# A change to a kernel

A Trainium2 kernel in Tile for eight cores. Each change is traced through the code before it is run; then its result is given, and at the end why.

## The inputs

From the reference program:

~~~python
kernel_name = 'mk_recurrent_d2_jaxref_r8_7eacc9'
~~~

The reference program's inputs, by name, type and shape, before any split over the cores:

~~~text
L0_attn_x: bfloat16 [4, 512, 128]
L0_attn_Wq: bfloat16 [128, 128]
L0_attn_Wk: bfloat16 [128, 128]
L0_attn_Wv: bfloat16 [128, 128]
L0_attn_Wo: bfloat16 [128, 128]
L0_attn_bo: bfloat16 [128]
L0_attn_wk_comp: bfloat16 [16]
L0_attn_wv_comp: bfloat16 [16]
L0_attn_pe: bfloat16 [16, 128]
L0_attn_Wg: bfloat16 [128, 3]
L0_attn_bg: bfloat16 [3]
L0_ffn_W1: bfloat16 [8, 128, 512]
L0_ffn_b1: bfloat16 [8, 512]
L0_ffn_W2: bfloat16 [8, 512, 128]
L0_ffn_b2: bfloat16 [8, 128]
L0_ffn_Wr: bfloat16 [128, 8]
L0_ffn_br: bfloat16 [8]
L1_attn_ln_w: bfloat16 [128]
L1_attn_ln_b: bfloat16 [128]
L1_attn_W_qkv: bfloat16 [128, 384]
L1_attn_b_qkv: bfloat16 [384]
L1_attn_W_proj: bfloat16 [128, 128]
L1_attn_b_proj: bfloat16 [128]
L1_ffn_gate_w: bfloat16 [128, 8]
L1_ffn_gate_b: bfloat16 [8]
L1_ffn_w1: bfloat16 [8, 128, 512]
L1_ffn_b1: bfloat16 [8, 512]
L1_ffn_w2: bfloat16 [8, 512, 128]
L1_ffn_b2: bfloat16 [8, 128]
~~~

## The kernel

This version passes the check below. Parts that the changes do not touch are left out, as marked.

~~~python
import functools
import ml_dtypes
import numpy as np
import concourse.bass as bass
import concourse.tile as tile
from concourse import mybir
from concourse.libnrt import (
    PhysicalAddress,
    get_dma_mask_from_physical,
    logical_to_physical_core_id,
)
F32 = mybir.dt.float32
BF = mybir.dt.bfloat16
# ... lines 14 to 16 left out
AX = mybir.AxisListType
BIG = 1.0e30
# ... lines 19 to 24 stand in the diff
    return np.ascontiguousarray(a.astype(ml_dtypes.bfloat16))
@functools.cache
def _tables():
# ... lines 28 to 78 stand in the diff
    return arm.logical % 8, phys
def _target(arm, rank):
    me, phys = _ranks(arm)
    pa = PhysicalAddress.from_phys(phys[rank], node_id=arm.node_id_4)
    return dict(
        pid=pa.pnc,
        routing_id=pa.rid,
        dma_engine_mask=get_dma_mask_from_physical(int(arm) % 128, phys[rank]),
    )
def kernel(tc, ins, outs):
# ... lines 89 to 105 stand in the diff
            return sb.tile(list(shape), dt, name=f"{name or 't'}_{cnt[0]}")
# ... lines 107 to 112 stand in the diff
        def mm(o, l, r, start, stop, chk=False):
# ... lines 114 to 231 stand in the diff
            bt = T([128, 1], F32, name + "b")
            v.memset(bt[:], bias)
            sc.activation(l[:], var, AF.Ln, scale=scale, bias=bt[:])
            r = T([128, rows], F32, name)
            sc.activation(r[:], l[:], AF.Exp, scale=sgn)
            return r, l
        W3s = T([128, 256], BF, "W3s")
        w3p = W3[:, 0:256].rearrange("p (a two) -> p a two", two=2)
# ... lines 240 to 250 stand in the diff
        v.tensor_copy(RT[:, :, 64:72], wblk[:, 1, :].unsqueeze(1).to_broadcast([128, 4, 8]))
        v.tensor_tensor(
            RT[:, :, 0:64].rearrange("p t (f b) -> p t f b", f=8),
            trig.unsqueeze(3).to_broadcast([128, 4, 8, 8]),
# ... lines 255 to 283 stand in the diff
        v.tensor_copy(glg[:], lgp[:, :, 0:3])
        m8 = T([128, 2, 8], F32, "m8")
# ... lines 286 to 288 left out
        v.tensor_tensor(rmask[:], sr[:], m8[:, :, 1:2].to_broadcast([128, 2, 8]), ALU.is_ge)
        rd = T([128, 2, 8], F32, "rd")
        v.tensor_tensor(rd[:], sr[:], m8[:, :, 0:1].to_broadcast([128, 2, 8]), ALU.subtract)
        rex = T([128, 2, 8], F32, "rex")
        sc.activation(rex[:], rd[:], AF.Exp)
        v.tensor_tensor(rex[:], rex[:], rmask[:], ALU.mult)
# ... lines 295 to 313 stand in the diff
                xnT[:, 256:512].unsqueeze(1).to_broadcast([128, 2, 256]),
                ALU.mult,
            )
        y0 = ACC([128, 2, 128])
        hT = T([128, 8, 4, 256], BF, "hT0")
        w1, w2 = W1s[0], W2s[0]
# ... lines 320 to 329 stand in the diff
                    mm(hp[:, k, :], b1v[:, e, :, c], rwT[:], False, True)
                sc.activation(hT[:, e, 2 * c2 : 2 * c2 + 2, :], hp[:], AF.Relu)
        def ffn0_down(e):
            for c in range(4):
                for t in range(2):
                    mm(
                        y0[:, t, :],
                        hT[:, e, c, 128 * t : 128 * t + 128],
                        w2[:, e, c, :],
                        False,
                        e == 7 and c == 3,
                    )
# ... lines 342 to 351 left out
        kT = T([128, 512], BF, "kT")
        v.tensor_tensor(kT[:], qk_s[:, 0, :], qk_s[:, 1, :], ALU.add)
        q12 = T([128, 2, 256], BF, "q12")
        v.tensor_tensor(q12[:, 0, :], qp[:, 0, :], Ct[:, 256:512], ALU.mult)
        v.tensor_tensor(q12[:, 1, :], qp[:, 1, :], St[:, 256:512], ALU.mult)
        qT = T([128, 256], BF, "qT")
        v.tensor_tensor(qT[:], q12[:, 0, :], q12[:, 1, :], ALU.add)
        qbd = T([128, 8, 4, 32], BF, "qbd")
        v.tensor_tensor(
            qbd[:],
            qT[:].rearrange("p (j q) -> p j q", j=8).unsqueeze(2).to_broadcast([128, 8, 4, 32]),
            hm.unsqueeze(1).unsqueeze(3).to_broadcast([128, 8, 4, 32]),
# ... lines 364 to 373 stand in the diff
            G[:],
# ... lines 375 to 382 stand in the diff
        mm(Up[:], W3[:, 128:256], G[:, 0:4, :, :], True, False)
        mm(Up[:], W3s[:, 128:256], G[:, 4:8, :, :], False, True)
        Uq = PS([128, 4])
        mm(Uq[:], W3[:, 0:128], Gqs[:, 0:4], True, False)
        mm(Uq[:], W3s[:, 0:128], Gqs[:, 4:8], False, True)
        Um = T([128, 4, 32], F32, "Um")
        v.tensor_tensor(Um[:], Up[:], fm.unsqueeze(2).to_broadcast([128, 4, 32]), ALU.mult)
        Uqm = T([128, 4], F32, "Uqm")
        v.tensor_tensor(Uqm[:], Uq[:], fm, ALU.mult)
        ckf = T([128, 32], F32, "ckf")
        v.reduce_sum(ckf[:], Um[:].rearrange("p f n -> p n f"), axis=AX.X)
# ... lines 394 to 397 left out
        kcs = T([128, 48], BF, "kcs")
        v.tensor_scalar(kcs[:, 0:32], ckf[:], pecs[:], None, ALU.add)
        impp = PS([128, 32])
        mm(impp[:], qsb[:].to_broadcast([128, 128]), kcs[:, 0:32], True, True)
# ... lines 402 to 404 left out
        v.max(im8[:], imps[:])
        ix8 = T([128, 8], U32, "ix8")
# ... lines 407 to 440 stand in the diff
                j = 4 * hh + k
                mm(vp[:, k, :], xnT[:, 224 + 32 * j : 288 + 32 * j], W3[:, 256:384], True, True)
            sc.activation(
                Vw[:, 4 * hh : 4 * hh + 4, :, 0:8],
                vp[:].rearrange("p j (h d) -> p j h d", h=16),
# ... lines 446 to 456 stand in the diff
        v.reduce_max(gmx[:], glg[:], axis=AX.X)
        v.tensor_tensor(glg[:], glg[:], gmx[:].unsqueeze(2).to_broadcast([128, 2, 3]), ALU.subtract)
        gex = T([128, 2, 3], F32, "gex")
        sc.activation(gex[:], glg[:], AF.Exp)
        gsm = T([128, 2], F32, "gsm")
        v.reduce_sum(gsm[:], gex[:], axis=AX.X)
        v.reciprocal(gsm[:], gsm[:])
        gat = T([128, 2, 3], F32, "gat")
        v.tensor_tensor(gat[:], gex[:], gsm[:].unsqueeze(2).to_broadcast([128, 2, 3]), ALU.mult)
        oT = T([128, 256], BF, "oT")
        PTs = []
        def l0_rows(t):
            R = T([128, 4, 4, 7], F32, "R")
            for i in range(4):
                P = slice(32 * i, 32 * i + 32)
                rp = PS([128, 4, 112])
                mm(rp[:], rep[P, :], msk2[P, 4 * t : 4 * t + 4, :], True, False)
                for k in range(4):
                    j = 4 * t + k
                    qa = qbd[P, j].rearrange("p c q -> p (c q)")
                    mm(rp[:, k, 0:64], qa, kT[P, 224 + 32 * j : 288 + 32 * j], False, False)
                    mm(rp[:, k, 64:112], qa, kcs[P, :], False, k == 3)
                v.tensor_reduce(
                    R[:, i, :, :], rp[:].rearrange("p j (s k) -> p j s k", k=16), AX.X, ALU.max
                )
            M3 = T([128, 4, 4, 3], F32, "M3")
            v.tensor_reduce(M3[:, :, :, 0:1], R[:, :, :, 0:4], AX.X, ALU.max)
            v.tensor_reduce(M3[:, :, :, 1:2], R[:, :, :, 4:6], AX.X, ALU.max)
            v.tensor_copy(M3[:, :, :, 2:3], R[:, :, :, 6:7])
            v.tensor_scalar(
                negm0[t][:, :, 0:12],
                M3[:].rearrange("p i j s -> p i (j s)"),
                -0.1 * BIG,
                -1.0,
                ALU.max,
                ALU.mult,
            )
            nTp = PS([128, 128], BF)
            te.transpose(nTp[:], negm0[t][:].rearrange("p i r -> p (i r)"), ident)
            nT = T([128, 128], BF, "nT")
            v.tensor_copy(nT[:], nTp[:])
            return nT
        def l0_exp(t, nT):
# ... lines 500 to 506 stand in the diff
                    mm(tp[:, k, :], msk2[P, j, :], rep[P, :], k == 0, False)
                    mm(tp[:, k, :], Aseg[P, k, :], nT[P, :], False, False)
                    mm(tp[0:64, k, :], kT[P, 224 + 32 * j : 288 + 32 * j], qa, False, False)
                    mm(tp[64:112, k, :], kcs[P, :], qa, False, k == 3)
                sc.activation(
                    PT[:, i, :, :, :],
                    tp[:].rearrange("p j (c q) -> p j c q", c=4),
                    AF.Exp,
                    scale=SCALE,
# ... lines 516 to 522 stand in the diff
                    h = 4 * i + c
                    for k in range(4):
                        j = 4 * t + k
                        Q = slice(32 * k, 32 * k + 32)
                        te.matmul(
                            ow[Q, h, :], PT[0:64, i, k, c, :], Vw[:, j, h, :], start=True, stop=True,
                            skip_group_check=True, tile_position=(0, 32 * k),
                        )
                        te.matmul(
                            ocs[Q, h, :], PT[64:112, i, k, c, :], Vcs[64:112, h, :], start=True, stop=True,
# ... lines 533 to 546 left out
            v.tensor_tensor(
                o3[:, 2], ow[:, :, 0:8], den[:, 2].unsqueeze(2).to_broadcast([128, 16, 8]), ALU.mult
# ... lines 549 to 551 left out
            v.tensor_tensor(o01[:], fl[:, 0], fl[:, 1], ALU.add)
            v.tensor_tensor(o01[:], o01[:], fl[:, 2], ALU.add)
            oTp = PS([128, 128], BF)
            te.transpose(oTp[:], o01[:], ident)
# ... lines 556 to 562 stand in the diff
            yc = T([128, 2, 128], F32, name + "y")
            v.tensor_scalar(yc[:], src, -40.0, None, ALU.max)
            sc.activation(e1[:], yc[:], AF.Exp, scale=-1.0)
            sc.activation(e1[:], e1[:], AF.Ln, bias=1.0)
            sc.activation(e1[:], e1[:], AF.Exp, scale=-1.0)
# ... lines 568 to 591 stand in the diff
            v.bn_stats(st6[:], x1[:, t, :])
            v.bn_aggr(mv1[:, t, :], st6[:])
        rs, lrs = rsqrt(mv1[:, :, 1], 2, scale=1.0 + EPS, bias=EPS * EPS, name="rs1")
        rstd1, _ = rsqrt(mv1[:, :, 1], 2, name="rstd1")
        irs = T([128, 2], F32, "irs")
        sc.activation(irs[:], lrs[:], AF.Exp, scale=0.5)
        ir2 = T([128, 2], F32, "ir2")
        v.tensor_tensor(ir2[:], irs[:], rstd1[:], ALU.mult)
# ... lines 600 to 610 left out
        for arm in tc.SwitchCoreId([mybir.EngineType.Pool], n=256):
            me, _ = _ranks(arm)
            cc.remote_dma(zoth[:], zT[:], remote_sem=cc.sems[0], **_target(arm, me ^ 1))
            cc.wait_inc(cc.sems[0], 16, acquire=[zoth[:]])
# ... lines 615 to 617 left out
        v.tensor_scalar(Wl[:], Wqkv[:], lnw32[:], None, ALU.mult)
        bcp = PS([128, 2])
        for k in range(2):
            mm(bcp[:, k : k + 1], Wqkv[:, 128 * k : 128 * k + 128], lnwb[:, 1:2], True, True)
        bcol = T([128, 2], F32, "bcol")
# ... lines 623 to 630 stand in the diff
        lg = T([128, 2, 8], F32, "lg")
        for t in range(2):
            v.scalar_tensor_tensor(lg[:, t, :], lp[:, t, :], ir2[:, t : t + 1], gb[:], ALU.mult, ALU.add)
# ... lines 634 to 639 left out
        v.tensor_tensor(ld[:], lg[:], n8[:, :, 0:1].to_broadcast([128, 2, 8]), ALU.subtract)
# ... lines 641 to 658 left out
        v.tensor_tensor(
            oh[:],
            iota8.unsqueeze(1).to_broadcast([128, 2, 8]),
            dif[:].unsqueeze(2).to_broadcast([128, 2, 8]),
            ALU.is_equal,
        )
        v.tensor_copy(wpad[:, :, 32:40], oh[:])
        v.tensor_tensor(lsum[:], lsum[:], ir2[:], ALU.mult)
        v.tensor_tensor(lex[:], lex[:], oh[:], ALU.mult)
# ... lines 668 to 679 stand in the diff
        v.tensor_scalar(q1[:], qp1[:], bcol[:, 0:1], None, ALU.add)
        qb1 = T([128, 4, 256], BF, "qb1")
        v.tensor_tensor(
            qb1[:],
            q1[:].unsqueeze(1).to_broadcast([128, 4, 256]),
            hm.unsqueeze(2).to_broadcast([128, 4, 256]),
# ... lines 686 to 709 stand in the diff
                zT[:].unsqueeze(1).to_broadcast([128, 2, 256]),
                ALU.mult,
# ... lines 712 to 738 stand in the diff
                        hT1[:, c, 128 * t : 128 * t + 128],
                        w2[:, 4 * eh : 4 * eh + 4, c, :],
# ... lines 741 to 743 left out
                v.tensor_tensor(
                    ys[:, t, 4 * eh : 4 * eh + 4, :],
                    yp[:],
                    oh[:, t, 4 * eh : 4 * eh + 4].unsqueeze(2).to_broadcast([128, 4, 128]),
# ... lines 748 to 793 stand in the diff
            v.tensor_tensor(
                on[:].rearrange("p (h d) -> p h d", h=16),
                o[:, :, 0:8],
                rc[:].unsqueeze(2).to_broadcast([128, 16, 8]),
                ALU.mult,
            )
            oTp = PS([128, 128], BF)
            te.transpose(oTp[:], on[:], ident)
            oT1 = T([128, 128], BF, "oT1")
# ... lines 803 to 823 stand in the diff
~~~

## The check

Each version is built for the chip and then run in the instruction-level simulator with its race detector on. The run must end, and the outputs must be finite and agree with the reference within bounds. A version can fail by a data race, a semaphore race, a deadlock, NaN or inf, wrong values, a read of memory that it has not written, or a refusal by the build. The simulator fills memory that was never written with NaN and refuses most reads of bytes that still belong to an earlier tile. Tile gives a tile its slot at its first write; tiles of one tag take their slots in the order in which the code first writes them, while other ready work may be reordered; a deadlock over slots is found when the kernel is built. The race detector takes semaphore waits and drains, with what follows from them, as order. Queue order serves between TensorE's matmuls and transposes, except in the row-tile case below; on another engine it does not order a compute instruction's write after an earlier compute instruction's read, whatever the distance. It also counts as data races, when nothing orders them, two engines on one PSUM bank and 32-partition quadrant, reads included; two matmuls from different row tiles of one tiling mode into one bank and quadrant; and two Pool instructions in which different Q7 cores both read or both write the same 16 partitions, the cores being counted from each operand's start partition. A wait on an engine's compute instruction covers its earlier compute instructions. Most reads of SBUF or PSUM bytes last written under another tensor's name are refused, padding included.

## Change 1, to the kernel above

~~~diff
--- before.py
+++ after.py
@@ -19,6 +19,7 @@
 SCALE = float(1.0 / np.sqrt(8.0))
 EPS = 1e-5
 GROUPS = [list(range(8))]
+ACT_SET = 6
 def input_shard_spec():
     return {"L0_attn_x": (("core_a", "core_b"), None, None)}
 def _bf(a):
@@ -28,51 +29,52 @@
     inv = 1.0 / 10000.0 ** (np.arange(4, dtype=np.float32) * 2.0 / 8)
     d = np.arange(128)
     f_of_d = (d % 8) // 2
-    cs, trig, mask, stab = [], [], [], []
+    cs, mask, stab = [], [], []
     for half in range(2):
         pos = np.concatenate([(1 - half) * 256 + np.arange(256), half * 256 + np.arange(256)])
         ang = pos[:, None].astype(np.float32) * inv[None, :]
         C, S = np.cos(ang), np.sin(ang)
         cs.append(np.concatenate([C.T[f_of_d], S.T[f_of_d]], axis=1))
-        tg = np.concatenate([C, S], axis=1).reshape(4, 128, 8).transpose(1, 0, 2)
-        trig.append(tg.reshape(128, 32))
         r = np.arange(32)[:, None]
-        mk = np.zeros((32, 8, 112), np.float32)
+        mk = np.zeros((32, 8, 96), np.float32)
         kk = np.arange(64)[None, :]
-        n = np.arange(32)
-        act = np.where(n < 16, (1 - half) * 16 + n, half * 16 + n - 16)[None, :]
+        n = np.arange(32)[None, :]
         for j in range(8):
             ok = (kk <= r + 32) & (kk > r)
             if half == 0 and j == 0:
                 ok = ok & (kk >= 32)
-            mk[:, j, 0:64] = np.where(ok, 0.0, -BIG)
+            mk[:, j, 0:64] = ~ok
             s = half * 256 + 32 * j + r
-            mk[:, j, 64:96] = np.where((act + 1) * 16 <= s, 0.0, -BIG)
-        mask.append(np.tile(mk.reshape(32, 896), (4, 1)))
-        st = half * 256 + 32 * np.arange(8)[None, :] + (np.arange(128) % 32)[:, None]
-        stab.append(np.concatenate([st, np.full((128, 1), 16.0 * half)], axis=1))
-    half_bf = np.stack([np.concatenate([cs[h], trig[h], mask[h]], axis=1) for h in range(2)])
-    half_f32 = np.stack(stab).astype(np.float32)
+            mk[:, j, 64:96] = (n + 1) * 16 > s
+        mask.append(np.tile(mk.reshape(32, 768), (4, 1)))
+        stab.append(half * 256 + 32 * np.arange(8)[None, :] + (d % 32)[:, None])
+    ang = np.arange(512)[:, None].astype(np.float32) * inv[None, :]
+    trig = np.concatenate([np.cos(ang), np.sin(ang)], axis=1).reshape(4, 128, 8).transpose(1, 0, 2)
     ident = np.eye(128, dtype=np.float32)
     rep = np.zeros((128, 128), np.float32)
     for i in range(4):
         for c in range(4):
-            rep[32 * i + np.arange(32), 32 * c + np.arange(32)] = 1
+            rep[32 * i + np.arange(32), 32 * c + np.arange(32)] = -BIG
     A = np.zeros((128, 4, 112), np.float32)
     for i in range(4):
         for j in range(4):
             A[32 * i + 3 * j + 0, j, 0:64] = 1
             A[32 * i + 3 * j + 1, j, 64:96] = 1
             A[32 * i + 3 * j + 2, j, 96:112] = 1
-    hm = (((d % 32) // 8)[:, None] == np.arange(4)[None, :]).astype(np.float32)
-    fm = (f_of_d[:, None] == np.arange(4)[None, :]).astype(np.float32)
+    c4 = np.arange(4)[None, :]
+    hm = (((d % 32) // 8)[:, None] == c4).astype(np.float32)
+    em = ((d % 32)[:, None] == (8 * c4 + 8) % 32).astype(np.float32)
+    fm = (f_of_d[:, None] == c4).astype(np.float32)
     ind = ((d // 16)[:, None] == np.arange(8)[None, :]).astype(np.float32)
-    com_bf = np.concatenate([ident, rep, A.reshape(128, 448), hm, fm, ind], axis=1)
+    ind16 = (d[:, None] == (d % 16)[None, :]).astype(np.float32)
+    com_a = np.concatenate([ident, ind16, hm, fm, ind, trig.reshape(128, 32)], axis=1)
+    com_b = np.concatenate([rep, A.reshape(128, 448)], axis=1)
     cneg = np.tile((-1e-30 * (np.arange(8) + 1))[None, :], (128, 1))
     iota8 = np.tile(np.arange(8)[None, :], (128, 1))
     kk16 = np.tile((np.arange(16) % 8)[None, :], (128, 1))
-    com_f32 = np.concatenate([cneg, iota8, kk16], axis=1).astype(np.float32)
-    return _bf(half_bf), half_f32, _bf(com_bf), com_f32
+    com_f32 = np.concatenate([cneg, iota8, kk16, hm, em, ident[:, 0:8]], axis=1)
+    half_f32 = np.stack([np.concatenate([com_f32, t], axis=1) for t in stab]).astype(np.float32)
+    return _bf(np.stack(cs)), _bf(np.stack(mask)), half_f32, _bf(com_a), _bf(com_b)
 def _ranks(arm):
     base = arm.logical - arm.logical % 8
     phys = [logical_to_physical_core_id(base + q, arm.node_id_4, trn_type="TRN2") for q in range(8)]
@@ -89,17 +91,19 @@
     nc = tc.nc
     out = outs[0]
     v, sc, g, te = nc.vector, nc.scalar, nc.gpsimd, nc.tensor
-    half_bf_np, half_f32_np, com_bf_np, com_f32_np = _tables()
-    t_half_bf = nc.inline_tensor(half_bf_np, name="t_half_bf")
+    cs_np, mask_np, half_f32_np, com_a_np, com_b_np = _tables()
+    t_cs = nc.inline_tensor(cs_np, name="t_cs")
+    t_mask = nc.inline_tensor(mask_np, name="t_mask")
     t_half_f32 = nc.inline_tensor(half_f32_np, name="t_half_f32")
-    t_com_bf = nc.inline_tensor(com_bf_np, name="t_com_bf")
-    t_com_f32 = nc.inline_tensor(com_f32_np, name="t_com_f32")
+    t_com_a = nc.inline_tensor(com_a_np, name="t_com_a")
+    t_com_b = nc.inline_tensor(com_b_np, name="t_com_b")
     pid = nc.partition_id()
     half = pid % 2
     sb_cm = tc.sbuf_pool(name="sb", bufs=1)
-    ps_cm = tc.psum_pool(name="ps", bufs=6)
+    ps_cm = tc.psum_pool(name="ps", bufs=4)
+    f_cm = tc.psum_pool(name="pf", bufs=2)
     acc_cm = tc.psum_pool(name="acc", bufs=2)
-    with sb_cm as sb, ps_cm as psp, acc_cm as accp:
+    with sb_cm as sb, ps_cm as psp, f_cm as fp, acc_cm as accp:
         cnt = [0]
         def T(shape, dt=BF, name=None):
             cnt[0] += 1
@@ -107,6 +111,9 @@
         def PS(shape, dt=F32):
             cnt[0] += 1
             return psp.tile(list(shape), dt, name=f"ps_{cnt[0]}", tag="ps")
+        def PF(shape, dt=F32):
+            cnt[0] += 1
+            return fp.tile(list(shape), dt, name=f"pf_{cnt[0]}", tag="pf")
         def ACC(shape, dt=F32):
             cnt[0] += 1
             return accp.tile(list(shape), dt, name=f"acc_{cnt[0]}", tag="acc")
@@ -114,118 +121,135 @@
             return te.matmul(o, l, r, start=start, stop=stop, skip_group_check=not chk)
         x_in = ins["L0_attn_x"]
         xr = T([128, 4, 128], BF, "x")
-        nc.sync.dma_start(
-            out=xr[:, 2:4, :],
-            in_=x_in[0, bass.ds(half * 256, 256), :].rearrange("(t p) d -> p t d", p=128),
-        )
-        nc.sync.dma_start(
-            out=xr[:, 0:2, :],
-            in_=x_in[0, bass.ds((1 - half) * 256, 256), :].rearrange("(t p) d -> p t d", p=128),
-        )
-        com = T([128, 720], BF, "com")
-        sc.dma_start(out=com[:], in_=t_com_bf[:, :])
+        nc.sync.dma_start(out=xr[:], in_=x_in[0, :, :].rearrange("(t p) d -> p t d", p=128))
+        com = T([128, 304], BF, "com")
+        sc.dma_start(out=com[:], in_=t_com_a[:, :])
+        sc.add_instruction(
+            mybir.InstLoadActFuncSet(
+                name=nc.get_next_instruction_name(), act_func_set_id=ACT_SET, ins=[], outs=[]
+            )
+        )
         ident = com[:, 0:128]
-        rep = com[:, 128:256]
-        Aseg = com[:, 256:704].rearrange("p (j k) -> p j k", j=4)
-        hm = com[:, 704:708]
-        fm = com[:, 708:712]
-        ind = com[:, 712:720]
+        ind16 = com[:, 128:256]
+        hm = com[:, 256:260]
+        fm = com[:, 260:264]
+        ind = com[:, 264:272]
+        trig = com[:, 272:304].rearrange("p (t f) -> p t f", t=4)
         W3 = T([128, 384], BF, "W3")
-        sc.dma_start(out=W3[:, 0:128], in_=ins["L0_attn_Wq"][:, :])
-        sc.dma_start(out=W3[:, 128:256], in_=ins["L0_attn_Wk"][:, :])
+        nc.sync.dma_start(out=W3[:, 128:256], in_=ins["L0_attn_Wk"][:, :])
+        nc.sync.dma_start(out=W3[:, 0:128], in_=ins["L0_attn_Wq"][:, :])
+        cst = T([128, 1024], BF, "cst")
+        nc.sync.dma_start(out=cst[:], in_=t_cs[bass.ds(half, 1), :, :].squeeze(0))
+        Ct, St = cst[:, 0:512], cst[:, 512:1024]
+        hf = T([128, 56], F32, "hf")
+        nc.sync.dma_start(out=hf[:], in_=t_half_f32[bass.ds(half, 1), :, :].squeeze(0))
+        cneg, iota8, kk16 = hf[:, 0:8], hf[:, 8:16], hf[:, 16:32]
+        hm32, em32, id8, spos = hf[:, 32:36], hf[:, 36:40], hf[:, 40:48], hf[:, 48:56]
         sc.dma_start(out=W3[:, 256:384], in_=ins["L0_attn_Wv"][:, :])
-        hb = T([128, 1952], BF, "hb")
-        nc.sync.dma_start(out=hb[:], in_=t_half_bf[bass.ds(half, 1), :, :].squeeze(0))
-        Ct = hb[:, 0:512]
-        St = hb[:, 512:1024]
-        trig = hb[:, 1024:1056].rearrange("p (t f) -> p t f", t=4)
-        mask = hb[:, 1056:1952].rearrange("p (j k) -> p j k", j=8)
-        hf = T([128, 9], F32, "hf")
-        nc.sync.dma_start(out=hf[:], in_=t_half_f32[bass.ds(half, 1), :, :].squeeze(0))
-        cf = T([128, 32], F32, "cf")
-        nc.sync.dma_start(out=cf[:], in_=t_com_f32[:, :])
-        cneg, iota8, kk16 = cf[:, 0:8], cf[:, 8:16], cf[:, 16:32]
+        W1s, W2s = [], []
+        for L in range(2):
+            W1s.append(T([128, 8, 512], BF, f"w1_{L}"))
+            W2s.append(T([128, 8, 4, 128], BF, f"w2_{L}"))
+        def load_w(L, n1, n2):
+            for hh in range(2):
+                es = slice(4 * hh, 4 * hh + 4)
+                nc.sync.dma_start(out=W1s[L][:, es, :], in_=ins[n1][es, :, :].rearrange("e p h -> p e h"))
+            for hh in range(2):
+                es = slice(4 * hh, 4 * hh + 4)
+                nc.sync.dma_start(
+                    out=W2s[L][:, es, :, :], in_=ins[n2][es, :, :].rearrange("e (p c) d -> p e c d", c=4)
+                )
+        wkv = T([128, 2], BF, "wkv")
+        v.memset(wkv[:], 0.0)
+        pe = T([128, 128], BF, "pe")
+        v.memset(pe[:], 0.0)
+        rowb = T([128, 400], BF, "rowb")
+        v.memset(rowb[:], 0.0)
+        g.dma_start(out=wkv[0:16, 0:1], in_=ins["L0_attn_wk_comp"][:].unsqueeze(1))
+        g.dma_start(out=wkv[0:16, 1:2], in_=ins["L0_attn_wv_comp"][:].unsqueeze(1))
         Wgr = T([128, 11], BF, "Wgr")
         g.dma_start(out=Wgr[:, 0:3], in_=ins["L0_attn_Wg"][:, :])
         g.dma_start(out=Wgr[:, 3:11], in_=ins["L0_ffn_Wr"][:, :])
-        bgr = T([1, 11], BF, "bgr")
-        g.dma_start(out=bgr[:, 0:3], in_=ins["L0_attn_bg"][:].unsqueeze(0))
-        g.dma_start(out=bgr[:, 3:11], in_=ins["L0_ffn_br"][:].unsqueeze(0))
-        wcol = T([128, 2], BF, "wcol")
-        for k, nme in enumerate(("L0_attn_wk_comp", "L0_attn_wv_comp")):
-            for r in range(8):
-                g.dma_start(out=wcol[16 * r : 16 * r + 16, k : k + 1], in_=ins[nme][:].unsqueeze(1))
-        pe = T([16, 128], BF, "pe")
-        g.dma_start(out=pe[:], in_=ins["L0_attn_pe"][:, :])
-        W1s, W2s = [], []
-        for L, n1, n2 in ((0, "L0_ffn_W1", "L0_ffn_W2"), (1, "L1_ffn_w1", "L1_ffn_w2")):
-            w1 = T([128, 8, 512], BF, f"w1_{L}")
-            w2 = T([128, 8, 4, 128], BF, f"w2_{L}")
-            for hh in range(2):
-                es = slice(4 * hh, 4 * hh + 4)
-                nc.sync.dma_start(out=w1[:, es, :], in_=ins[n1][es, :, :].rearrange("e p h -> p e h"))
-            for hh in range(2):
-                es = slice(4 * hh, 4 * hh + 4)
-                nc.sync.dma_start(
-                    out=w2[:, es, :, :], in_=ins[n2][es, :, :].rearrange("e (p c) d -> p e c d", c=4)
-                )
-            W1s.append(w1)
-            W2s.append(w2)
+        g.dma_start(out=rowb[0:1, 0:3], in_=ins["L0_attn_bg"][:].unsqueeze(0))
+        g.dma_start(out=rowb[0:1, 3:11], in_=ins["L0_ffn_br"][:].unsqueeze(0))
+        g.dma_start(out=pe[0:16, :], in_=ins["L0_attn_pe"][:, :])
+        comb = T([128, 576], BF, "comb")
+        nc.sync.dma_start(out=comb[:], in_=t_com_b[:, :])
+        rep = comb[:, 0:128]
+        Aseg = comb[:, 128:576].rearrange("p (j k) -> p j k", j=4)
+        msk2 = T([128, 8, 112], BF, "msk2")
+        nc.sync.dma_start(
+            out=msk2[:, :, 0:96],
+            in_=t_mask[bass.ds(half, 1), :, :].squeeze(0).rearrange("p (j k) -> p j k", j=8),
+        )
+        load_w(0, "L0_ffn_W1", "L0_ffn_W2")
+        b1pad = T([128, 512], BF, "b1pad")
+        g.memset(b1pad[:], 0.0)
+        b2pad = T([128, 128], BF, "b2pad")
+        g.memset(b2pad[:], 0.0)
+        g.dma_start(out=b1pad[0:8, :], in_=ins["L0_ffn_b1"][:, :])
+        g.dma_start(out=b2pad[0:8, :], in_=ins["L0_ffn_b2"][:, :])
+        g.dma_start(out=rowb[0:1, 16:144], in_=ins["L0_attn_bo"][:].unsqueeze(0))
         Wo = T([128, 128], BF, "Wo")
-        sc.dma_start(out=Wo[:], in_=ins["L0_attn_Wo"][:, :])
-        bo = T([1, 128], BF, "bo")
-        g.dma_start(out=bo[:], in_=ins["L0_attn_bo"][:].unsqueeze(0))
-        b1bd = T([8, 8, 512], BF, "b1bd")
-        v.memset(b1bd[:], 0.0)
+        nc.sync.dma_start(out=Wo[:], in_=ins["L0_attn_Wo"][:, :])
+        xo = T([128, 2, 128], BF, "xo")
+        nc.sync.dma_start(
+            out=xo[:],
+            in_=x_in[0, bass.ds(half * 256, 256), :].rearrange("(t p) d -> p t d", p=128),
+        )
+        b1bd = T([128, 8, 512], BF, "b1bd")
         for e in range(8):
-            g.dma_start(out=b1bd[e : e + 1, e, :], in_=ins["L0_ffn_b1"][e : e + 1, :])
-        b2_0 = T([8, 128], BF, "b2_0")
-        g.dma_start(out=b2_0[:], in_=ins["L0_ffn_b2"][:, :])
+            g.tensor_scalar(b1bd[:, e, :], b1pad[:], id8[:, e : e + 1], None, ALU.mult)
+        Wqkv = T([128, 384], BF, "Wqkv")
+        nc.sync.dma_start(out=Wqkv[:], in_=ins["L1_attn_W_qkv"][:, :])
+        load_w(1, "L1_ffn_w1", "L1_ffn_w2")
+        Wp = T([128, 128], BF, "Wp")
+        nc.sync.dma_start(out=Wp[:], in_=ins["L1_attn_W_proj"][:, :])
         lnwb = T([128, 2], BF, "lnwb")
         g.dma_start(out=lnwb[:, 0:1], in_=ins["L1_attn_ln_w"][:].unsqueeze(1))
         g.dma_start(out=lnwb[:, 1:2], in_=ins["L1_attn_ln_b"][:].unsqueeze(1))
-        Wqkv = T([128, 384], BF, "Wqkv")
-        sc.dma_start(out=Wqkv[:], in_=ins["L1_attn_W_qkv"][:, :])
         bqk = T([128, 2], BF, "bqk")
-        g.dma_start(out=bqk[:, 0:1], in_=ins["L1_attn_b_qkv"][0:128].unsqueeze(1))
-        g.dma_start(out=bqk[:, 1:2], in_=ins["L1_attn_b_qkv"][128:256].unsqueeze(1))
+        g.dma_start(out=bqk[:], in_=ins["L1_attn_b_qkv"][0:256].rearrange("(k p) -> p k", p=128))
         bv = T([1, 128], BF, "bv")
         g.dma_start(out=bv[:], in_=ins["L1_attn_b_qkv"][256:384].unsqueeze(0))
-        Wp = T([128, 128], BF, "Wp")
-        sc.dma_start(out=Wp[:], in_=ins["L1_attn_W_proj"][:, :])
-        bp = T([1, 128], BF, "bp")
-        g.dma_start(out=bp[:], in_=ins["L1_attn_b_proj"][:].unsqueeze(0))
         gw = T([128, 8], BF, "gw")
         g.dma_start(out=gw[:], in_=ins["L1_ffn_gate_w"][:, :])
         gb = T([128, 8], BF, "gb")
         g.dma_start(out=gb[:], in_=ins["L1_ffn_gate_b"][:].partition_broadcast(128))
-        b1_1 = T([8, 512], BF, "b1_1")
-        g.dma_start(out=b1_1[:], in_=ins["L1_ffn_b1"][:, :])
-        b2_1 = T([8, 128], BF, "b2_1")
-        g.dma_start(out=b2_1[:], in_=ins["L1_ffn_b2"][:, :])
-        ones = T([128, 128], BF, "ones")
-        v.memset(ones[:], 1.0)
+        b1o = T([128, 512], BF, "b1o")
+        g.memset(b1o[:], 0.0)
+        b2o = T([128, 128], BF, "b2o")
+        g.memset(b2o[:], 0.0)
+        g.dma_start(out=b1o[32:40, :], in_=ins["L1_ffn_b1"][:, :])
+        g.dma_start(out=b2o[32:40, :], in_=ins["L1_ffn_b2"][:, :])
+        g.dma_start(out=rowb[0:1, 144:272], in_=ins["L1_attn_b_proj"][:].unsqueeze(0))
+        onerow = ident[:, 0:1].to_broadcast([128, 128])
+        rwp = T([128, 2, 128], BF, "rwp")
+        v.memset(rwp[:], 0.0)
+        xcs = T([128, 128], BF, "xcs")
+        v.memset(xcs[:], 0.0)
+        wvp = T([128, 128], BF, "wvp")
+        v.memset(wvp[:], 0.0)
         Vw = T([64, 8, 16, 9], BF, "Vw")
-        g.memset(Vw[:], 1.0)
+        v.memset(Vw[:], 1.0)
         Vcs = T([128, 16, 18], BF, "Vcs")
-        g.memset(Vcs[:], 0.0)
-        g.memset(Vcs[64:96, :, 8:9], 1.0)
-        g.memset(Vcs[96:128, :, 17:18], 1.0)
+        v.memset(Vcs[:], 0.0)
+        v.memset(Vcs[64:96, :, 8:9], 1.0)
+        v.memset(Vcs[96:128, :, 17:18], 1.0)
+        negm0 = [T([128, 4, 32], BF, "negm0") for _ in range(2)]
+        for t in range(2):
+            v.memset(negm0[t][:], 0.0)
         V1 = T([128, 4, 16, 9], BF, "V1")
         g.memset(V1[:], 1.0)
-        negm0 = [T([128, 4, 32], BF, "negm0") for _ in range(2)]
-        negm1 = [[T([128, 4, 32], BF, "negm1") for _ in range(4)] for _ in range(2)]
-        for t in range(2):
-            g.memset(negm0[t][:], 0.0)
-            for c in range(4):
-                g.memset(negm1[t][c][:], 0.0)
-        wpad = T([128, 2, 64], BF, "wpad")
+        negm1 = T([128, 2, 4, 4, 32], BF, "negm1")
+        g.memset(negm1[:], 0.0)
+        wpad = T([128, 2, 128], BF, "wpad")
         g.memset(wpad[:], 0.0)
-        every = T([128, 7, 2, 128], BF, "every")
-        g.memset(every[:], 0.0)
+        every = [T([128, 7, 128], BF, "every") for _ in range(2)]
         zoth = T([128, 256], BF, "zoth")
-        g.memset(zoth[:], 0.0)
-        cc_cm = tc.collective(replica_groups=GROUPS, shared_outs=[zoth[:], every[:]], sems=2)
+        cc_cm = tc.collective(
+            replica_groups=GROUPS, shared_outs=[zoth[:], every[0][:], every[1][:]], sems=3
+        )
         cc = cc_cm.__enter__()
         def rsqrt(var, rows, scale=1.0, bias=EPS, sgn=-0.5, name="rs"):
             l = T([128, rows], F32, name + "l")
@@ -240,11 +264,15 @@
         w3sp = W3s[:].rearrange("p (a two) -> p a two", two=2)
         v.tensor_scalar(w3sp[:, :, 0], w3p[:, :, 1], -1.0, None, ALU.mult)
         v.tensor_copy(w3sp[:, :, 1], w3p[:, :, 0])
+        wcx = PS([128, 2])
+        mm(wcx[:], ind16, wkv[:], True, True)
+        pec = PS([128, 1])
+        mm(pec[:], pe[:], wkv[:, 0:1], True, True)
         wblk = T([128, 2, 8], F32, "wblk")
         v.tensor_tensor(
             wblk[:],
             ind.unsqueeze(1).to_broadcast([128, 2, 8]),
-            wcol[:].unsqueeze(2).to_broadcast([128, 2, 8]),
+            wcx[:].unsqueeze(2).to_broadcast([128, 2, 8]),
             ALU.mult,
         )
         RT = T([128, 4, 72], BF, "RT")
@@ -255,29 +283,28 @@
             wblk[:, 0, :].unsqueeze(1).unsqueeze(1).to_broadcast([128, 4, 8, 8]),
             ALU.mult,
         )
-        pec = PS([128, 1])
-        mm(pec[:], pe[:], wcol[0:16, 0:1], True, True)
         pecs = T([128, 1], F32, "pecs")
         v.tensor_copy(pecs[:], pec[:])
+        v.tensor_copy(wvp[0:16, 64:96], wkv[0:16, 1:2].to_broadcast([16, 32]))
         mv = T([128, 4, 2], F32, "mv")
         xn = T([128, 4, 128], BF, "xn")
-        for t in (2, 3, 0, 1):
+        for t in range(4):
             st6 = T([128, 6], F32, "st6")
             v.bn_stats(st6[:], xr[:, t, :])
             v.bn_aggr(mv[:, t, :], st6[:])
         rstd, _ = rsqrt(mv[:, :, 1], 4, name="rstd0")
-        for t in (2, 3, 0, 1):
+        for t in range(4):
             v.tensor_scalar(xn[:, t, :], xr[:, t, :], mv[:, t, 0:1], rstd[:, t : t + 1], ALU.subtract, ALU.mult)
         xTp = PS([128, 512], BF)
-        for t in (2, 3, 0, 1):
+        for t in range(4):
             te.transpose(xTp[:, 128 * t : 128 * t + 128], xn[:, t, :], ident)
         xnT = T([128, 512], BF, "xnT")
-        v.tensor_copy(xnT[:, 256:512], xTp[:, 256:512])
-        v.tensor_copy(xnT[:, 0:256], xTp[:, 0:256])
+        v.tensor_copy(xnT[:, 256:512], xTp[:, bass.ds(half * 256, 256)])
+        v.tensor_copy(xnT[:, 0:256], xTp[:, bass.ds((1 - half) * 256, 256)])
         lgp = PS([128, 2, 11])
         for t in range(2):
             mm(lgp[:, t, :], xnT[:, 256 + 128 * t : 384 + 128 * t], Wgr[:], True, False)
-            mm(lgp[:, t, :], ones[0:1, :], bgr[:], False, True)
+            mm(lgp[:, t, :], onerow, rowb[:, 0:11], False, True)
         sr = T([128, 2, 8], F32, "sr")
         v.tensor_tensor(sr[:], lgp[:, :, 3:11], cneg.unsqueeze(1).to_broadcast([128, 2, 8]), ALU.max)
         glg = T([128, 2, 3], F32, "glg")
@@ -295,19 +322,18 @@
         rsum = T([128, 2], F32, "rsum")
         v.reduce_sum(rsum[:], rex[:], axis=AX.X)
         v.reciprocal(rsum[:], rsum[:])
-        rw = T([128, 2, 8], BF, "rw")
-        v.tensor_tensor(rw[:], rex[:], rsum[:].unsqueeze(2).to_broadcast([128, 2, 8]), ALU.mult)
-        rwTp = PS([8, 256], BF)
-        for t in range(2):
-            te.transpose(rwTp[:, 128 * t : 128 * t + 128], rw[:, t, :], ident)
-        rwT = T([8, 256], BF, "rwT")
+        v.tensor_tensor(rwp[:, :, 0:8], rex[:], rsum[:].unsqueeze(2).to_broadcast([128, 2, 8]), ALU.mult)
+        rwTp = PS([128, 256], BF)
+        for t in range(2):
+            te.transpose(rwTp[:, 128 * t : 128 * t + 128], rwp[:, t, :], ident)
+        rwT = T([128, 256], BF, "rwT")
         v.tensor_copy(rwT[:], rwTp[:])
         xe = T([128, 8, 256], BF, "xe")
         for e2 in range(4):
-            bp_ = PS([128, 2, 256])
+            bp_ = PF([128, 2, 256])
             for k in range(2):
                 e = 2 * e2 + k
-                mm(bp_[:, k, :], ident[0:8, e : e + 1].to_broadcast([8, 128]), rwT[:], True, True)
+                mm(bp_[:, k, :], ident[:, e : e + 1].to_broadcast([128, 128]), rwT[:], True, True)
             v.tensor_tensor(
                 xe[:, 2 * e2 : 2 * e2 + 2, :],
                 bp_[:],
@@ -320,10 +346,10 @@
         w1v = w1[:].rearrange("p e (q c) -> p e q c", c=4)
         b1v = b1bd[:].rearrange("p e (q c) -> p e q c", c=4)
         for t in range(2):
-            mm(y0[:, t, :], rwT[:, 128 * t : 128 * t + 128], b2_0[:], t == 0, False)
+            mm(y0[:, t, :], rwT[:, 128 * t : 128 * t + 128], b2pad[:], t == 0, False)
         def ffn0_up(e):
             for c2 in range(2):
-                hp = PS([128, 2, 256])
+                hp = PF([128, 2, 256])
                 for k in range(2):
                     c = 2 * c2 + k
                     mm(hp[:, k, :], w1v[:, e, :, c], xe[:, e, :], True, False)
@@ -364,10 +390,10 @@
             ALU.mult,
         )
         Gp = PS([128, 4, 80])
-        for t in (2, 3, 0, 1):
+        for t in range(4):
             mm(Gp[:, t, 0:72], xn[:, t, :], RT[:, t, :], True, True)
         Gq = PS([128, 8])
-        for n_, t in enumerate((2, 3, 0, 1)):
+        for n_, t in enumerate(range(4)):
             mm(Gq[:], xn[:, t, :], trig[:, t, :], n_ == 0, n_ == 3)
         G = T([128, 8, 4, 8], BF, "G")
         sc.activation(
@@ -375,8 +401,7 @@
             Gp[:, :, 0:64].rearrange("p t (f b) -> p f t b", f=8),
             AF.Copy,
         )
-        xcs = T([128, 48], BF, "xcs")
-        sc.activation(xcs[:, 0:32].rearrange("p (t b) -> p t b", t=4), Gp[:, :, 64:72], AF.Copy)
+        sc.activation(xcs[:, 64:96].rearrange("p (t b) -> p t b", t=4), Gp[:, :, 64:72], AF.Copy)
         Gqs = T([128, 8], BF, "Gqs")
         sc.activation(Gqs[:], Gq[:], AF.Copy)
         Up = PS([128, 4, 32])
@@ -407,34 +432,26 @@
         v.max_index(ix8[:], im8[:], imps[:])
         for i in range(2):
             idx = v.value_load(ix8[0:1, i : i + 1], min_val=0, max_val=31)
-            v.tensor_copy(kcs[:, 32 + 8 * i : 40 + 8 * i], kT[:, bass.ds(idx * 16, 8)])
-            v.tensor_copy(xcs[:, 32 + 8 * i : 40 + 8 * i], xnT[:, bass.ds(idx * 16, 8)])
+            col = (idx * 16 + (1 - half) * 256) % 512
+            v.tensor_copy(kcs[:, 32 + 8 * i : 40 + 8 * i], kT[:, bass.ds(col, 8)])
+            v.tensor_copy(xcs[:, 96 + 8 * i : 104 + 8 * i], xnT[:, bass.ds(col, 8)])
         ixf = T([128, 2], F32, "ixf")
         v.tensor_copy(ixf[:], ix8[:, 0:2])
-        v.tensor_scalar(ixf[:], ixf[:], 16.0, None, ALU.mult)
-        wrap = T([128, 2], F32, "wrap")
-        sh = T([128, 1], F32, "sh")
-        v.tensor_scalar(sh[:], hf[:, 8:9], -16.0, 256.0, ALU.mult, ALU.add)
-        v.tensor_scalar(ixf[:], ixf[:], sh[:], None, ALU.add)
-        v.tensor_scalar(wrap[:], ixf[:], 512.0, -512.0, ALU.is_ge, ALU.mult)
-        v.tensor_tensor(ixf[:], ixf[:], wrap[:], ALU.add)
         pos = T([128, 2, 8], F32, "pos")
-        v.tensor_tensor(
+        v.scalar_tensor_tensor(
             pos[:],
             ixf[:].unsqueeze(2).to_broadcast([128, 2, 8]),
+            16.0,
             kk16.rearrange("p (i k) -> p i k", i=2),
+            ALU.mult,
             ALU.add,
         )
-        psm = T([128, 8, 16], F32, "psm")
         v.tensor_tensor(
-            psm[:],
+            msk2[:, :, 96:112],
             pos[:].rearrange("p i k -> p (i k)").unsqueeze(1).to_broadcast([128, 8, 16]),
-            hf[:, 0:8].unsqueeze(2).to_broadcast([128, 8, 16]),
+            spos.unsqueeze(2).to_broadcast([128, 8, 16]),
             ALU.is_gt,
         )
-        msk2 = T([128, 8, 112], BF, "msk2")
-        g.tensor_copy(msk2[:, :, 0:96], mask[:, :, 0:96])
-        v.tensor_scalar(msk2[:, :, 96:112], psm[:], -BIG, None, ALU.mult)
         for hh in range(2):
             vp = PS([64, 4, 128])
             for k in range(4):
@@ -446,11 +463,8 @@
                 AF.Copy,
             )
         vcp = PS([128, 128])
-        wvp = T([16, 48], BF, "wvp")
-        v.memset(wvp[:], 0.0)
-        v.tensor_copy(wvp[:, 0:32], wcol[0:16, 1:2].to_broadcast([16, 32]))
-        mm(vcp[64:112, :], xcs[:], W3[:, 256:384], True, False)
-        mm(vcp[64:112, :], wvp[:], pe[:], False, True)
+        mm(vcp[:], xcs[:], W3[:, 256:384], True, False)
+        mm(vcp[:], wvp[:], pe[:], False, True)
         v.tensor_copy(Vcs[64:96, :, 0:8], vcp[64:96, :].rearrange("p (h d) -> p h d", h=16))
         v.tensor_copy(Vcs[96:112, :, 9:17], vcp[96:112, :].rearrange("p (h d) -> p h d", h=16))
         gmx = T([128, 2], F32, "gmx")
@@ -500,7 +514,7 @@
             PT = T([112, 4, 4, 4, 32], BF, "PT")
             for i in range(4):
                 P = slice(32 * i, 32 * i + 32)
-                tp = PS([112, 4, 128])
+                tp = PF([112, 4, 128])
                 for k in range(4):
                     j = 4 * t + k
                     qa = qbd[P, j].rearrange("p c q -> p (c q)")
@@ -516,7 +530,7 @@
                 )
             return PT
         def l0_pv(t, PT):
-            ow = PS([128, 16, 9])
+            ow = ACC([128, 16, 9])
             ocs = PS([128, 16, 18])
             for i in range(4):
                 for c in range(4):
@@ -556,7 +570,7 @@
             v.tensor_copy(oT[:, 128 * t : 128 * t + 128], oTp[:])
             s0 = PS([128, 128])
             mm(s0[:], oT[:, 128 * t : 128 * t + 128], Wo[:], True, False)
-            mm(s0[:], ones[0:1, :], bo[:], False, True)
+            mm(s0[:], onerow, rowb[:, 16:144], False, True)
             return s0
         def silu(src, name):
             e1 = T([128, 2, 128], F32, name + "e")
@@ -568,24 +582,22 @@
             gt = T([128, 2, 128], F32, name + "g")
             v.tensor_tensor(gt[:], e1[:], src, ALU.mult)
             return gt
-        for e in range(4):
+        nT0 = l0_rows(0)
+        nT1 = l0_rows(1)
+        PT0 = l0_exp(0, nT0)
+        PT1 = l0_exp(1, nT1)
+        for e in range(8):
             ffn0_up(e)
-        nT0 = l0_rows(0)
-        PT0 = l0_exp(0, nT0)
-        nT1 = l0_rows(1)
-        PT1 = l0_exp(1, nT1)
-        for e in range(4):
-            ffn0_down(e)
-        for e in range(4, 8):
-            ffn0_up(e)
-            ffn0_down(e)
+            if e:
+                ffn0_down(e - 1)
+        ffn0_down(7)
         g0 = silu(y0[:], "g0")
         x1 = T([128, 2, 128], F32, "x1")
         for t, PT in ((0, PT0), (1, PT1)):
             s0 = l0_pv(t, PT)
             tmp = T([128, 128], F32, "tmp")
             v.tensor_tensor(tmp[:], g0[:, t, :], s0[:], ALU.mult)
-            v.tensor_tensor(x1[:, t, :], tmp[:], xr[:, 2 + t, :], ALU.add)
+            v.tensor_tensor(x1[:, t, :], tmp[:], xo[:, t, :], ALU.add)
         mv1 = T([128, 2, 2], F32, "mv1")
         for t in range(2):
             st6 = T([128, 6], F32, "st6b")
@@ -623,8 +635,7 @@
         v.tensor_tensor(bcol[:], bcp[:], bqk[:], ALU.add)
         bvp = PS([1, 128])
         mm(bvp[:], lnwb[:, 1:2], Wqkv[:, 256:384], True, True)
-        bvr = T([1, 128], BF, "bvr")
-        v.tensor_tensor(bvr[:], bvp[:], bv[:], ALU.add)
+        v.tensor_tensor(rowb[0:1, 272:400], bvp[:], bv[:], ALU.add)
         lp = PS([128, 2, 8])
         for t in range(2):
             mm(lp[:, t, :], zT[:, 128 * t : 128 * t + 128], gw[:], True, True)
@@ -668,12 +679,11 @@
         v.tensor_tensor(
             wpad[:, :, 0:8], lex[:], lsum[:].unsqueeze(2).to_broadcast([128, 2, 8]), ALU.mult
         )
-        wTp = PS([64, 256], BF)
+        wTp = PS([128, 256], BF)
         for t in range(2):
             te.transpose(wTp[:, 128 * t : 128 * t + 128], wpad[:, t, :], ident)
-        wT = T([64, 256], BF, "wT")
+        wT = T([128, 256], BF, "wT")
         v.tensor_copy(wT[:], wTp[:])
-        oh_bf = wpad[:, :, 32:40]
         qp1 = PS([128, 256])
         mm(qp1[:], Wl[:, 0:128], zT[:], True, True)
         q1 = T([128, 256], BF, "q1")
@@ -686,24 +696,31 @@
             ALU.mult,
         )
         k1 = T([128, 512], BF, "k1")
+        k1x = T([128, 4, 512], BF, "k1x")
         def kv1(src, o):
             kp_ = PS([128, 256])
             mm(kp_[:], Wl[:, 128:256], src, True, True)
             sc.activation(k1[:, 256 * o : 256 * o + 256], kp_[:], AF.Identity, bias=bcol[:, 1:2])
+            for c in range(4):
+                eng = g if c % 2 or o == 0 else v
+                ks = slice(256 * o, 256 * o + 256)
+                eng.tensor_scalar(
+                    k1x[:, c, ks], k1[:, ks], hm32[:, c : c + 1], em32[:, c : c + 1], ALU.mult, ALU.add
+                )
             vp_ = PS([128, 2, 128])
             for t in range(2):
                 mm(vp_[:, t, :], src[:, 128 * t : 128 * t + 128], Wl[:, 256:384], True, False)
-                mm(vp_[:, t, :], ones[0:1, :], bvr[:], False, True)
+                mm(vp_[:, t, :], onerow, rowb[:, 272:400], False, True)
             sc.activation(
                 V1[:, 2 * o : 2 * o + 2, :, 0:8], vp_[:].rearrange("p t (h d) -> p t h d", h=16), AF.Copy
             )
         kv1(zT[:], 0)
         xe1 = T([128, 8, 256], BF, "xe1")
         for e2 in range(4):
-            bp_ = PS([128, 2, 256])
+            bp_ = PF([128, 2, 256])
             for k in range(2):
                 e = 2 * e2 + k
-                mm(bp_[:, k, :], ident[0:8, e : e + 1].to_broadcast([8, 128]), wT[0:8, :], True, True)
+                mm(bp_[:, k, :], ident[:, e : e + 1].to_broadcast([128, 128]), wT[:], True, True)
             v.tensor_tensor(
                 xe1[:, 2 * e2 : 2 * e2 + 2, :],
                 bp_[:],
@@ -712,27 +729,21 @@
             )
         w1, w2 = W1s[1], W2s[1]
         w1v1 = w1[:].rearrange("p e (q c) -> p e q c", c=4)
-        b1v1 = b1_1[:].rearrange("p (q c) -> p q c", c=4)
-        ohT = wT[32:40, :]
-        b1o = T([40, 512], BF, "b1o")
-        g.dma_start(out=b1o[32:40, :], in_=ins["L1_ffn_b1"][:, :])
         b1ov = b1o[:].rearrange("p (q c) -> p q c", c=4)
-        b2o = T([40, 128], BF, "b2o")
-        g.dma_start(out=b2o[32:40, :], in_=ins["L1_ffn_b2"][:, :])
         hT1 = T([128, 4, 256], BF, "hT1")
         for c2 in range(2):
-            hp = PS([128, 2, 256])
+            hp = PF([128, 2, 256])
             for k in range(2):
                 c = 2 * c2 + k
                 for e in range(8):
                     mm(hp[:, k, :], w1v1[:, e, :, c], xe1[:, e, :], e == 0, False)
-                mm(hp[:, k, :], b1ov[32:40, :, c], ohT, False, True)
+                mm(hp[:, k, :], b1ov[:, :, c], wT[:], False, True)
             sc.activation(hT1[:, 2 * c2 : 2 * c2 + 2, :], hp[:], AF.Relu)
         y1 = ACC([128, 2, 128])
         ys = T([128, 2, 8, 128], BF, "ys")
         for t in range(2):
             for eh in range(2):
-                yp = PS([128, 4, 128])
+                yp = PF([128, 4, 128])
                 for c in range(4):
                     mm(
                         yp[:],
@@ -748,46 +759,41 @@
                     ALU.mult,
                 )
         for t in range(2):
-            mm(y1[:, t, :], wT[32:40, 128 * t : 128 * t + 128], b2o[32:40, :], t == 0, False)
+            mm(y1[:, t, :], wT[:, 128 * t : 128 * t + 128], b2o[:], t == 0, False)
         for t in range(2):
             for e in range(8):
                 mm(y1[:, t, :], ident, ys[:, t, e, :], False, e == 7)
         g1 = silu(y1[:], "g1")
         kv1(zoth[:], 1)
-        res = T([128, 2, 128], BF, "res")
-        def l1_unit(t, c, o):
+        res = [T([128, 128], BF, "res") for _ in range(2)]
+        def l1_rows(t, c):
+            row = (8 * c + 8) % 32
             for i in range(4):
                 P = slice(32 * i, 32 * i + 32)
                 rp = PS([128, 512])
                 mm(rp[:], qb1[P, c, 128 * t : 128 * t + 128], k1[P, :], True, True)
                 with nc.allow_low_precision(reason="softmax shift"):
-                    v.tensor_reduce(negm1[t][c][:, i, 0:1], rp[:], AX.X, ALU.max, negate=True)
-            nTp = PS([128, 128], BF)
-            te.transpose(nTp[:], negm1[t][c][:].rearrange("p i r -> p (i r)"), ident)
-            nT = T([128, 128], BF, "nT1")
-            v.tensor_copy(nT[:], nTp[:])
+                    v.tensor_reduce(negm1[:, t, c, i, row : row + 1], rp[:], AX.X, ALU.max, negate=True)
+            nTp = ACC([128, 128], BF)
+            te.transpose(nTp[:], negm1[:, t, c].rearrange("p i r -> p (i r)"), ident)
+            qx = T([128, 128], BF, "qx")
+            v.tensor_tensor(qx[:], nTp[:], qb1[:, c, 128 * t : 128 * t + 128], ALU.add)
+            return qx
+        def l1_exp(t, c, qx):
             PT = T([128, 4, 4, 128], BF, "PT1")
             for i in range(4):
                 P = slice(32 * i, 32 * i + 32)
-                tp = PS([128, 4, 128])
+                tp = PF([128, 4, 128])
                 for kt in range(4):
-                    mm(tp[:, kt, :], ones[32 * i : 32 * i + 32, :], nT[P, :], kt == 0, False)
-                    mm(
-                        tp[:, kt, :],
-                        k1[P, 128 * kt : 128 * kt + 128],
-                        qb1[P, c, 128 * t : 128 * t + 128],
-                        False,
-                        kt == 3,
-                    )
+                    mm(tp[:, kt, :], k1x[P, c, 128 * kt : 128 * kt + 128], qx[P, :], kt == 0, kt == 3)
                 sc.activation(PT[:, i, :, :], tp[:], AF.Exp, scale=SCALE)
+            return PT
+        def l1_pv(c, PT, o):
             for i in range(4):
                 h = 4 * i + c
                 for kt in range(4):
                     mm(o[:, h, :], PT[:, i, kt, :], V1[:, kt, h, :], kt == 0, kt == 3)
-        for t in range(2):
-            o = ACC([128, 16, 9])
-            for c in range(4):
-                l1_unit(t, c, o)
+        def l1_out(t, o):
             rc = T([128, 16], F32, "rc")
             v.reciprocal(rc[:], o[:, :, 8])
             on = T([128, 128], BF, "on")
@@ -803,21 +809,37 @@
             v.tensor_copy(oT1[:], oTp[:])
             sp = PS([128, 128])
             mm(sp[:], oT1[:], Wp[:], True, False)
-            mm(sp[:], ones[0:1, :], bp[:], False, True)
+            mm(sp[:], onerow, rowb[:, 144:272], False, True)
             s1 = T([128, 128], F32, "s1")
             v.tensor_tensor(s1[:], z[:, t, :], sp[:], ALU.add)
             v.tensor_tensor(s1[:], s1[:], g1[:, t, :], ALU.mult)
-            v.tensor_tensor(res[:, t, :], s1[:], x1[:, t, :], ALU.add)
-        for arm in tc.SwitchCoreId([mybir.EngineType.Pool], n=256):
-            me, phys = _ranks(arm)
-            if me != 0:
-                cc.remote_dma(every[:, me - 1, :, :], res[:], remote_sem=cc.sems[1], **_target(arm, 0))
-            else:
-                n_in = sum(get_dma_mask_from_physical(phys[q], phys[0]).bit_count() for q in range(1, 8))
-                cc.wait_inc(cc.sems[1], n_in, acquire=[every[:]])
+            v.tensor_tensor(res[t][:], s1[:], x1[:, t, :], ALU.add)
+            for arm in tc.SwitchCoreId([mybir.EngineType.Pool], n=256):
+                me, phys = _ranks(arm)
+                if me != 0:
+                    cc.remote_dma(
+                        every[t][:, me - 1, :], res[t][:], remote_sem=cc.sems[1 + t], **_target(arm, 0)
+                    )
+                else:
+                    n_in = sum(
+                        get_dma_mask_from_physical(phys[q], phys[0]).bit_count() for q in range(1, 8)
+                    )
+                    cc.wait_inc(cc.sems[1 + t], n_in, acquire=[every[t][:]])
+        us = [(t, c) for t in range(2) for c in range(4)]
+        os_ = [ACC([128, 16, 9]), None]
+        qxs = {0: l1_rows(*us[0]), 1: l1_rows(*us[1])}
+        for n, (t, c) in enumerate(us):
+            PT = l1_exp(t, c, qxs[n])
+            if n + 2 < 8:
+                qxs[n + 2] = l1_rows(*us[n + 2])
+            if n == 4:
+                os_[1] = ACC([128, 16, 9])
+            l1_pv(c, PT, os_[t])
+            if c == 3:
+                l1_out(t, os_[t])
         cc_cm.__exit__(None, None, None)
         of = out[:, :, :].rearrange("b s d -> (b s) d")
-        nc.sync.dma_start(out=of[0:256, :].rearrange("(t p) d -> p t d", p=128), in_=res[:])
-        nc.sync.dma_start(
-            out=of[256:2048, :].rearrange("(r t p) d -> p r t d", p=128, t=2), in_=every[:]
-        )
+        rest = of[256:2048, :].rearrange("(r t p) d -> p r t d", p=128, t=2)
+        for t in range(2):
+            nc.sync.dma_start(out=of[128 * t : 128 * t + 128, :], in_=res[t][:])
+            nc.sync.dma_start(out=rest[:, :, t, :], in_=every[t][:])
~~~

### Trace

1. Hunks in diff order.
 - Tables: mask becomes 0/1 with 96 columns, `rep` holds -BIG, compressed blocks n are numbered globally, and `ind16`, `em` and `id8` are new.
 - Pools: `ps` goes from 6 to 4, a new `pf` has 2, and `acc` stays at 2.
 - Loads: x in global order, `xo`, an activation-set load, zero-padded `wkv`, `pe`, `rowb`, `b1pad`, `b2pad`, `b1o`, `b2o`; `b1bd` is built on Pool.
 - Shared tiles: `every` becomes two tiles, `sems=3`, and the memsets of `every` and `zoth` go.
 - L0: dynamic reads of `xTp`, new `col`, `pos`, `msk2`, `vcp`; `ow` moves to ACC; FFN order changes.
 - L1: `k1x`, `qx`, a split pipeline, two tail sends on each of cores 1 to 7, four output DMAs.

2. Table widths. com_a is 128+128+4+4+8+32 = 304; com_b is 128+448 = 576. The float table is 8+8+16+4+4+8 = 48, plus 8 for `stab`, which gives 56. The slices `hm32` 32:36, `em32` 36:40, `id8` 40:48 and `spos` 48:56 match. Mask is 8*96 = 768, viewed as [8,96] into `msk2[:, :, 0:96]`. These agree.

3. Does global order meet local order correctly? `xTp` is global. `xnT[:, 256:512]` takes `half*256`, and `xnT[:, 0:256]` takes the other half, so `xnT` and `kT` stay local. Gp uses global xn with global trig, so `kcs[:, 0:32]` and `xcs[:, 64:96]` are global, as is the mask `(n + 1) * 16 > s`. For half 0, block 0 sits at local column (0+256)%512 = 256; block 31 sits at (496+256)%512 = 240; half 1 leaves 496. These are the right columns, and the largest access ends at 504. `pos` is index*16 + kk, compared with global `spos`; no wrap is needed.

4. Mask sign: `rep[P, :]` at -BIG times 0/1 gives 0 or -BIG, the old sum. The row maximum and its -0.1*BIG clamp work on the same values. The selected columns 96:112 come from `is_gt` as 0/1, written before `l0_rows`.

5. Padding operands. `onerow` is column 0 of the identity, so the product picks row 0 of `rowb`; the other rows are zero by `v.memset(rowb[:], 0.0)`. `ind16` yields wkv[m%16]. `rwp` is zeroed outside 0:8, so `rwT` rows 8:128 are zero. `b1bd[:, e, :]` is b1pad times a diagonal column, leaving row e alone. In L1, `wT` has weights in rows 0:8 and one-hot in 32:40, while `b1o` and `b2o` are nonzero only in 32:40. For vcp, xcs fills output rows 64:112 and wvp rows 64:96. Everything is written before use. New Pool compute starts at partition 0, so its cores keep their own 16-partition shares.

6. PSUM: 4+2+2 = 8 banks, the full eight that the Trainium skill's PSUM page gives per partition. PF tiles are at most 4*128*4 = 2048 bytes, one bank. Each row tile i in `l1_rows` and `l1_exp` has a separate tile.

7. Can ACC lock up? First writes run: y0, ow for t=0, ow for t=1, y1, then nTp0, nTp1, nTp2, os0, nTp3, nTp4, nTp5. y0 is last read in silu before the ow tiles need its slot; y1 is last read by g1. From n=0, os0 holds one slot while each nTp is freed by `qx`. At n=3, nTp5 comes, then pv and `l1_out(0)` free os0. At n=4, nTp6 precedes os1; os1 holds one slot and nTp7 the other. There is no cycle. PF tiles are each read by the next evacuation, so two slots suffice. PS lifetimes in omitted lines cannot be formed.

8. The L1 shift: is the extra row clear of the head? For c=0 the row is 8 and the head occupies 0:8; for c=2 the row is 24 and the head 16:24; for c=3 the row wraps to 0 and the head is 24:32. `qb1` is zero there, so `qx` puts the negated maximum in that row. `k1x` is k1*hm+em, which is 1 there and 0 in the other nonhead rows. The product is qk minus maximum. Both halves of k1x are written by the two `kv1` calls before `l1_exp`.

9. Pool order at the tail: cores 1 to 7 send t=0, then t=1, on `cc.sems[1 + t]`, and core 0 waits for the full count on each. The two streams have separate semaphores, so one cannot fill the other's count. Senders wait for nothing from core 0 at the tail, and no later compute needs Pool.

10. `zoth` without its memset: each core receives from `me ^ 1`, and `acquire=[zoth[:]]` precedes `kv1(zoth[:], 1)`. Every core's bytes are written.

11. `every` without its memset: who writes it on core 3? The sender executes `cc.remote_dma(every[t][:, me - 1, :], res[t][:], ..., **_target(arm, 0))`, whose destination is rank 0. On core 0, slots 0 to 6 come from ranks 1 to 7 and are acquired. On core 3 no remote write arrives and no local one remains. Yet the ending is outside any arm: `nc.sync.dma_start(out=rest[:, :, t, :], in_=every[t][:])`. Each of cores 1 to 7 therefore reads 7*128*2 = 1792 bytes per partition, twice, of never-written SBUF. The old `g.memset(every[:], 0.0)` supplied those bytes. No printed line replaces it; listing the tiles in `shared_outs` shows no data write.

12. `bqk` is one DMA with a last-dimension step of 128; the DMA page lowers such a step to one descriptor per element, 256 in all, far below the limit. The added activation-table load takes no tensor operand. Its set number cannot be resolved to a set name here; the Trainium skill gives a set holding Exp and Ln together and puts the cheap functions in every set.

13. Weighing: arithmetic, slot order and synchronization trace cleanly. The remaining fault is step 11, met on every schedule on seven cores, at the final DMA. Whether those cores' rows are compared is not printed, which leaves room for a pass; the forecast is a read of unwritten memory, appearing as NaN in those output rows.

Verdict before the run: it reads memory that it has not written, or goes out of bounds (chance of passing: 42 in 100).

### Result

The version read memory that it had not written, or went out of bounds.

~~~text
concourse.bass_interp.WorkerFailure: Worker process crashed during simulation: 2 (exit code 1), 3 (exit code 1), 4 (exit code 1), 5 (exit code 1), 6 (exit code 1), 7 (exit code 1), 8 (exit code 1)
Worker 2 raised RuntimeError: Attempt to read data for sbuf tensor every_40_220 (id: 45) accessed memory that's uninitialized
(The other workers' errors are in this exception's `raised`, and on stderr.)
~~~

## Trying a fix

Step 11 found this fault. Counting the `T` calls gives `every_40` to `every[0]`, which the first output DMA of `every` reads. Workers 2 to 8 fit ranks 1 to 7, which receive nothing in `every`; worker 1, rank 0, is absent. `every[1]` needs the same zeros.

~~~diff
--- before.py
+++ after.py
@@ -247,4 +247,6 @@
         g.memset(wpad[:], 0.0)
         every = [T([128, 7, 128], BF, "every") for _ in range(2)]
+        for t in range(2):
+            g.memset(every[t][:], 0.0)
         zoth = T([128, 256], BF, "zoth")
         cc_cm = tc.collective(
~~~

Both tiles are filled on every core before `tc.collective` is entered, where the old memset stood, so the final DMAs find written bytes and the remote writes to rank 0 come after. No space is added, and `zoth` is written on every core by its peer. The failing workers had reached the last output, so no deadlock is expected; a race or wrong value reported only after the run remains the risk. Chance of passing: 85 in 100.

The patched version passed the check.

The run confirms that zeroing both tiles before `tc.collective` lets the version pass; it was not run on a chip. The patch cures the fault, since the bytes are really written. It gives up one part of the change, the removal of the memset of `every`, and puts two Pool memsets in its place. It was tested only as a pair, so the run does not prove the need of the one for `every[1]` by itself. The message named only the read of `every[0]`, which is not the last of the four output DMAs, so it did not show that the failing workers had reached the last output.

## Why change 1 failed

The rule that decides comes from the check: SBUF that was never written may as a rule not be read by an output DMA. An entry in `shared_outs` writes nothing, and `cc.wait_inc` only declares a count to come, so neither stands in for data on a core into whose `every` tiles nobody sends. Before the change, `g.memset(every[:], 0.0)` protected the output DMA on cores 1 to 7. On a chip the DMA would likely just copy stale bytes there (not run).

The trace in hindsight. Step 11 decided it: it asked who writes `every` on a core other than rank 0 and reached the unguarded final DMA. Its 1792 bytes per partition, twice, recounts correctly.

Step 13 is false in "appearing as NaN in those output rows": the simulator refused the read itself with a RuntimeError. For the same reason, "Whether those cores' rows are compared" left no room for a pass.

The patched version passes without a `zoth` memset, which agrees with step 10, and shows that the added activation-table load passes this check; which set the number in step 12 names stays open. Step 7 left PS lifetimes to omitted lines; that version built and ran.

To carry over. When a change drops the initial fill of a buffer that peers fill by remote DMA, check on each rank that some write reaches every byte read there, above all where the read stands outside the per-core switch and the sends target one rank.
